# A change to a kernel

A Trainium2 kernel in raw Bass. Each change is traced through the code before it is run; then its result is given, and at the end why.

## The inputs

From the reference program:

~~~python
kernel_name = 'mk_perceiver_d4_seqx_r4_e7b688'
~~~

The reference program's inputs, by name, type and shape:

~~~text
x: float32 [32, 32, 256]
ctx_1024: float32 [32, 257, 256]
mask_BxS2_ff1: float32 [32, 257]
L0_xattn_wq: float32 [256, 256]
L0_xattn_wk: float32 [256, 256]
L0_xattn_wv: float32 [256, 256]
L0_xattn_ln_gamma: float32 [256]
L0_xattn_ln_beta: float32 [256]
L0_xattn_dense_w: float32 [256, 256]
L0_xattn_dense_b: float32 [256]
L0_attn_W_Q: float32 [256, 256]
L0_attn_W_K: float32 [256, 256]
L0_attn_W_V: float32 [256, 256]
L0_attn_W_O: float32 [256, 256]
L0_ffn_scale: float32 [256]
L0_ffn_centroids: float32 [8, 256]
L0_ffn_up_w: float32 [8, 256, 1024]
L0_ffn_down_w: float32 [8, 512, 256]
L1_xattn_ln_g: float32 [256]
L1_xattn_ln_b: float32 [256]
L1_xattn_cln_g: float32 [256]
L1_xattn_cln_b: float32 [256]
L1_xattn_Wq: float32 [256, 1024]
L1_xattn_Wkv: float32 [256, 128]
L1_xattn_Wo: float32 [1024, 256]
L1_xattn_Wff1: float32 [256, 2048]
L1_xattn_Wff2: float32 [1024, 256]
L1_attn_W_attn: float32 [1536, 256]
L1_attn_W_proj: float32 [256, 1024]
L1_ffn_gate_w: float32 [8, 256]
L1_ffn_gate_b: float32 [8]
L1_ffn_w1: float32 [8, 256, 1024]
L1_ffn_b1: float32 [8, 1024]
L1_ffn_w3: float32 [8, 256, 1024]
L1_ffn_b3: float32 [8, 1024]
L1_ffn_w2: float32 [8, 512, 256]
L1_ffn_b2: float32 [8, 256]
L1_ffn_sw1: float32 [256, 1024]
L1_ffn_sb1: float32 [1024]
L1_ffn_sw3: float32 [256, 1024]
L1_ffn_sb3: float32 [1024]
L1_ffn_sw2: float32 [512, 256]
L1_ffn_sb2: float32 [256]
L2_xattn_Wq: float32 [256, 256]
L2_xattn_bq: float32 [256]
L2_xattn_Wk: float32 [256, 256]
L2_xattn_bk: float32 [256]
L2_xattn_Wv: float32 [256, 256]
L2_xattn_bv: float32 [256]
L2_xattn_Wo: float32 [256, 256]
L2_xattn_bo: float32 [256]
L2_attn_w_q: float32 [256, 256]
L2_attn_w_k: float32 [256, 64]
L2_attn_w_v: float32 [256, 64]
L2_attn_w_o: float32 [256, 256]
L2_ffn_gate_w: float32 [8, 256]
L2_ffn_expert_w: float32 [8, 256, 256]
L3_xattn_Wq: float32 [256, 512]
L3_xattn_Wkv: float32 [256, 1024]
L3_xattn_Wout: float32 [512, 256]
L3_xattn_gm: float32 [256]
L3_xattn_bm: float32 [256]
L3_xattn_gl: float32 [256]
L3_xattn_bl: float32 [256]
L3_attn_Wq: float32 [256, 256]
L3_attn_Wk: float32 [256, 256]
L3_attn_Wv: float32 [256, 256]
L3_attn_gq: float32 [16]
L3_attn_gk: float32 [16]
L3_attn_Wo: float32 [256, 256]
L3_attn_bo: float32 [256]
L3_attn_ln_w: float32 [256]
L3_attn_ln_b: float32 [256]
L3_ffn_Wg: float32 [256, 6]
L3_ffn_bg: float32 [6]
L3_ffn_W1: float32 [6, 256, 512]
L3_ffn_b1: float32 [6, 512]
L3_ffn_W2: float32 [6, 512, 256]
L3_ffn_b2: float32 [6, 256]
~~~

## The kernel

This version passes the check below. Parts that the changes do not touch are left out, as marked.

~~~python
from contextlib import ExitStack
import concourse.bass as bass
import numpy as np
from concourse import mybir
F32 = mybir.dt.float32
ALU = mybir.AluOpType
ACT = mybir.ActivationFunctionType
AX = mybir.AxisListType
P = 128
B, S, D = 32, 32, 256
CTX = 257
NT = B * S // P
C = D // P
# ... lines 14 to 22 left out
        self.H = self.sb("H", [P, NT, D])
        self.HT = self.sb("HT", [P, C, NT * P])
        self.weights = [self.sb("weights0", [P, 6400]), self.sb("weights1", [P, 10880])]
        self.ident = self.sb("ident", [P, P])
# ... lines 27 to 35 left out
        self.PS = es.enter_context(nc.psum_tensor("PS", [P, 8, 512], F32))
        self.consts_in = self.sem("consts_in")
# ... lines 38 to 46 left out
    def sb(self, name, shape, es=None):
        return (es or self.es).enter_context(self.nc.sbuf_tensor(name, shape, F32))
    def sem(self, name):
        self.sems.append(self.nc.alloc_semaphore(name=name))
        return self.sems[-1]
# ... lines 52 to 84 left out
        self.sem, self.n, self.i = core.sem(name), 0, None
# ... lines 86 to 100 left out
        self.core = core
# ... lines 102 to 125 left out
        self.core = core
# ... lines 127 to 135 left out
        for half in range(2):
# ... lines 137 to 142 left out
    def scalar(self, act, dst, scale=None, bias=None):
        c, nc, n = self.core, self.core.nc, self.uses["act"]
        self.uses["act"] += 1
        for half in range(2):
# ... lines 147 to 155 left out
    def vector(self, dve, dst, scale=None, bias=None):
        c, nc, n = self.core, self.core.nc, self.uses["dve"]
        self.uses["dve"] += 1
        for half in range(2):
# ... lines 160 to 171 left out
def bcast(ap, axis, n):
    shape = list(ap.shape)
    shape.insert(axis, n)
    return ap.unsqueeze(axis).to_broadcast(shape)
class SelfAttention:
    def __init__(self, core, es, name, kind, scale):
        self.core, self.name, self.kind, self.scale = core, name, kind, scale
        sb = lambda n, shape: core.sb(f"{name}_{n}", shape, es)
        sem = lambda n: core.sem(f"{name}_{n}")
        self.Q, self.K, self.V = (sb(n, [P, NT, D]) for n in "QKV")
        self.QT, self.KT = (sb(n, [P, C, NT * P]) for n in ("QT", "KT"))
        self.spread = [sb(f"spread{i}", [P, C, TB, 8, S]) for i in range(2)]
        self.scores = [sb(f"scores{i}", [P, 16, S]) for i in range(2)]
        self.probs = [sb(f"probs{i}", [P, 16, S]) for i in range(2)]
        self.probsT = [sb(f"probsT{i}", [P, 16, S]) for i in range(2)]
        self.top = [sb(f"top{i}", [P, 16]) for i in range(2)]
        self.factor = sb("factor", [P, NT, 16])
        self.qk_done, self.v_done = sem("qk_done"), sem("v_done")
        self.qk_copied, self.v_copied = sem("qk_copied"), sem("v_copied")
# ... lines 191 to 197 left out
        nc, PS = self.core.nc, self.core.PS
# ... lines 199 to 210 left out
        nc, PS = self.core.nc, self.core.PS
# ... lines 212 to 216 left out
        nc, PS = self.core.nc, self.core.PS
# ... lines 218 to 234 left out
        nc, PS = self.core.nc, self.core.PS
# ... lines 236 to 258 left out
        nc, PS = self.core.nc, self.core.PS
# ... lines 260 to 279 left out
        nc, PS, step = self.core.nc, self.core.PS, self.core.dve_step
# ... lines 281 to 316 left out
        nc, PS = self.core.nc, self.core.PS
# ... lines 318 to 325 left out
    def output_vector(self, dve, bias=None):
        nc, PS, X = self.core.nc, self.core.PS, self.core.X
# ... lines 328 to 344 left out
def at_least(eng, sem, value):
    if not isinstance(value, int) or value > 0:
        eng.wait_ge(sem, value)
class Experts:
    def __init__(self, core, es, name, layer, kind, n, width):
        self.core, self.name, self.kind, self.n, self.layer, self.width = core, name, kind, n, layer, width
        sb = lambda x, shape: core.sb(f"{name}_{x}", shape, es)
        sem = lambda x: core.sem(f"{name}_{x}")
        self.pairs = 2 if kind == "swiglu" else 1
        self.per_half = 4 * self.pairs
        self.hidden = [sb(f"hidden{i}", [P, 4, 512]) for i in range(2)]
        self.side = [sb(f"side{i}", [P, 512]) for i in range(2)]
# ... lines 357 to 361 left out
        self.up_done, self.side_done = sem("up_done"), sem("side_done")
        self.hidden_done, self.down_done, self.summed = sem("hidden_done"), sem("down_done"), sem("summed")
# ... lines 364 to 424 left out
        nc, PS, w = self.core.nc, self.core.PS, self.slots[slot]
# ... lines 426 to 443 left out
        nc, PS = self.core.nc, self.core.PS
# ... lines 445 to 455 left out
    def step_scalar(self, e, slot):
        nc, PS, act, w = self.core.nc, self.core.PS, self.act, self.slots[slot]
        for u in range(2 * self.per_half):
# ... lines 459 to 464 left out
            elif self.kind == "gelu":
                if u % self.per_half == 0:
                    at_least(act, self.down_done, e * 8 + (4 * half - 4))
                nc.scalar.activation(self.hidden[half][:, m, :], PS[:, bank, :], ACT.Gelu,
                                     bias=w["b1"][:, m:m + 1]).then_inc(self.hidden_done, 1)
            else:
# ... lines 471 to 474 left out
                if pair == 0:
# ... lines 476 to 478 left out
                    nc.scalar.activation(self.sigmoid[u // 2 % 2][:], self.gated[u // 2 % 2][:], ACT.Sigmoid,
                                         scale=1.702).then_inc(self.sigmoid_done, 1)
# ... lines 481 to 491 left out
    def units(self, e, slot, half):
        nc, PS, dve, w, step = self.core.nc, self.core.PS, self.dve, self.slots[slot], self.core.dve_step
# ... lines 494 to 519 left out
        nc, PS, dve = self.core.nc, self.core.PS, self.dve
# ... lines 521 to 537 left out
    nc, PS, n = core.nc, core.PS, wg.shape[2]
# ... lines 539 to 544 left out
        self.core, self.n = core, n
        self.gateT = core.sb(f"{name}_gateT", [n, NT * P], es)
        self.flipped, self.copied, self.done, self.added = (core.sem(f"{name}_bias_{x}") for x in ("flipped", "copied", "done", "added"))
    def tensor(self, pe, gate, gate_done, b2):
        nc, PS = self.core.nc, self.core.PS
# ... lines 550 to 560 left out
        nc, PS, X = self.core.nc, self.core.PS, self.core.X
# ... lines 562 to 566 left out
def exists(b):
    return not isinstance(b, int) or b < B
# ... lines 569 to 583 left out
        self.core = core
# ... lines 585 to 652 left out
def l0_cross(core, load_next):
    nc, PS, norm, flip, dve_step = core.nc, core.PS, core.norm, core.flip, core.dve_step
# ... lines 655 to 665 left out
    with ExitStack() as es:
        sb = lambda name, shape: core.sb("l0x_" + name, shape, es)
        ctxT = [sb(f"ctxT{i}", [P, C, CTX]) for i in range(2)]
# ... lines 669 to 820 left out
        def _(dve):
# ... lines 822 to 845 left out
            def keys_values(k_rows, v_rows, psum, scale, em_cols):
                n = psum.shape[1]
                for h in range(n):
                    nc.vector.tensor_scalar(scale[:, 2 * h + 1:2 * h + 2], scale[:, 2 * h + 1:2 * h + 2],
                                            em_cols[:, h, 1:2], None, ALU.mult)
                    last = nc.vector.scalar_tensor_tensor(k_rows[:, h, :], psum[:, h, 0, :], scale[:, 2 * h:2 * h + 1],
                                                          gamma[0:psum.shape[0], :], ALU.mult, ALU.mult)
                dve_step(dve, last)
                for h in range(n):
                    nc.vector.scalar_tensor_tensor(v_rows[:, h, :, 0:P], psum[:, h, 1, :].rearrange("p (c d) -> p c d", c=C),
                                                   scale[:, 2 * h + 1:2 * h + 2],
                                                   gamma[0:psum.shape[0], :].rearrange("p (c d) -> p c d", c=C), ALU.mult, ALU.mult)
                    nc.vector.tensor_copy(v_rows[:, h, :, P:RW], bcast(em_cols[:, h, :], 1, C))
                dve_step(dve, nc.vector.tensor_tensor(k_rows, k_rows, bcast(beta[0:psum.shape[0], :], 1, n), ALU.add))
                return nc.vector.tensor_scalar(k_rows, k_rows, 0.0, 1e-6, ALU.max, ALU.add)
# ... lines 861 to 869 left out
            def prepare(b, j):
                dve.wait_ge(std_done, b + 2)
                dve_step(dve, nc.vector.reciprocal(rstd[j][:], std[j][:]))
                nc.vector.tensor_scalar(vr_one[j][:], vr_left[:], core.ident[0:B, bass.ds(b, 1)], None, ALU.mult)
                keys_values(kp[j][:], vr[j][:], PS[:, 2 * j:2 * j + 2, :].rearrange("p t (k d) -> p t k d", k=2), rstd[j][:],
                            em[:, b, :, :]).then_inc(kv_ready, 1)
# ... lines 876 to 913 left out
def l0_self(core, load_next):
# ... lines 915 to 918 left out
    with ExitStack() as es:
# ... lines 920 to 927 left out
        def _(pe):
            pe.wait_ge(core.consts_in, 16)
# ... lines 930 to 969 left out
def l0_feed_forward(core, load_next):
    nc, PS, norm, flip, dve_step = core.nc, core.PS, core.norm, core.flip, core.dve_step
    E = EXPERTS[2][0]
    w = core.arena(2)
    cent, scale, number = w.take(C, E), w.take(C), w.take(E)
    with ExitStack() as es:
        ex = Experts(core, es, "l0f", 2, "glu", *EXPERTS[2])
        sb = lambda n, shape: core.sb("l0f_" + n, shape, es)
# ... lines 978 to 991 left out
        def _(pe):
            pe.wait_ge(core.consts_in, 16)
# ... lines 994 to 996 left out
            for t in range(NT):
                for c in range(C):
                    tok = slice(t * P, (t + 1) * P)
# ... lines 1000 to 1006 left out
        def _(act):
# ... lines 1008 to 1013 left out
            nc.scalar.activation(size[:], size[:], ACT.Sqrt, bias=core.eps6, scale=1.0 / D).then_inc(rooted, 1)
            act.wait_ge(core.weights_in[2], 16)
            flip.scalar(act, XT, scale)
            ex.scalar(act)
        @block.vector
        def _(dve):
# ... lines 1020 to 1030 left out
            flip.vector(dve, XT, scale)
# ... lines 1032 to 1041 left out
def l1_cross(core, load_next):
    nc, PS, norm, flip, dve_step, cn = core.nc, core.PS, core.norm, core.flip, core.dve_step, core.ctx_norm
    HB = 8
    DH = 64
    w = core.arena(3)
    wq, wkv, wo = w.take(C, HB * P), w.take(C, 3 * DH), w.take(HB, D)
    ff1, ff2 = w.take(C, 2 * HB * P), w.take(HB, D)
    ln_g, ln_b, cln_g, cln_b = w.take(C), w.take(C), w.take(C), w.take(C)
    scale = DH ** -0.5
    U = 4
    with ExitStack() as es:
        sb = lambda n, shape: core.sb("l1x_" + n, shape, es)
        two = lambda n, shape: [sb(f"{n}{i}", shape) for i in range(2)]
# ... lines 1055 to 1070 stand in the diff
        pv_done, out_copied, out_done = sem("pv_done"), sem("out_copied"), sem("out_done")
        block = es.enter_context(nc.Block())
        @block.sync
# ... lines 1074 to 1079 stand in the diff
                    sp.dma_start(ctx[j][:], core.dram["ctx"][2 * i + (j + 2), 0:2 * P, :].rearrange("(h p) d -> p h d", p=P)).then_inc(cn.slot_in[j], 16)
# ... lines 1081 to 1094 stand in the diff
            pe.wait_ge(core.weights_in[3], 16)
            flip.tensor(pe, core.H, normed_done, 0)
            flip.ready(pe, "pe")
            for n in range(2 * HB):
                o, half = n // 2, n % 2
# ... lines 1100 to 1105 left out
            for n in range(2 * HB):
                m, half = n // 2, n % 2
                if n >= 2:
                    pe.wait_ge(hidden_done, n - 1)
                for g in range(2):
                    for c in range(C):
                        done = nc.tensor.matmul(PS[:, 2 * (n % 2) + g, :], ff1[:, c, (g * HB + m) * P:(g * HB + m + 1) * P],
                                                core.HT[:, c, half * 512:(half + 1) * 512], start=(c == 0), stop=(c == 1))
                done.then_inc(up_done, 1)
            pe.wait_ge(hidden_done, 2 * HB)
            pe.wait_ge(q_copied, 2 * HB)
            for t in range(NT):
                if t >= 3:
                    pe.wait_ge(ff_added, t - 2)
                for m in range(HB):
                    done = nc.tensor.matmul(PS[:, 4 + t % 3, 0:D], hidden[:, m, t * P:(t + 1) * P], ff2[:, m, :], start=(m == 0), stop=(m == HB - 1))
# ... lines 1122 to 1198 stand in the diff
                                            wo[:, m, :], start=(m == 0), stop=(m == HB - 1))
                if t % 2:
                    done.then_inc(out_done, 1)
        @block.scalar
        def _(act):
# ... lines 1204 to 1208 left out
            for n in range(2 * HB):
                o, half = n // 2, n % 2
                act.wait_ge(q_done, n + 1)
                nc.scalar.copy(QT[:, o, half * 512:(half + 1) * 512], PS[:, 4 + n % 4, :]).then_inc(q_copied, 1)
            for n in range(2 * HB):
# ... lines 1214 to 1228 stand in the diff
                    done = nc.scalar.activation(probs[j][:, u, :], PS[:, u, 0:CTX], ACT.Exp, bias=top[j][:, u:u + 1], scale=scale,
                                                accum_out=total[j][:, u:u + 1])
# ... lines 1231 to 1253 stand in the diff
            over_batches(act, first, turn, last)
        @block.vector
        def _(dve):
            dve.wait_ge(core.x_in, 16)
            norm.vector(dve, core.X, core.H, rows_done)
            dve.wait_ge(rows_done, NT)
            norm.vector(dve, core.H, core.H, normed_done)
            dve.wait_ge(core.weights_in[3], 16)
            flip.vector(dve, core.HT, ln_g, ln_b)
            if not cn.computed:
                cn.vector_stats(dve, ctx)
# ... lines 1265 to 1271 stand in the diff
            if not cn.computed:
                cn.vector_finish(dve)
            for c in range(C):
                done = nc.vector.tensor_scalar(last_cols[:, c, :], cn.lastT[:, c, :], cln_g[:, c:c + 1], cln_b[:, c:c + 1], ALU.mult, ALU.add)
# ... lines 1276 to 1294 stand in the diff
                nc.vector.tensor_scalar(top[j][:], top[j][:], -scale, None, ALU.mult).then_inc(top_done, 1)
            def weights(b, j):
                dve.wait_ge(exps_done, b + 1)
                dve_step(dve, nc.vector.reciprocal(total[j][:], total[j][:]))
                for u in range(U):
                    done = nc.vector.tensor_scalar(probs[j][:, u, :], probs[j][:, u, :], total[j][:, u:u + 1], None, ALU.mult)
# ... lines 1301 to 1326 stand in the diff
            for n in range(NT // 2):
                dve.wait_ge(out_done, n + 1)
                x = core.X[:, 2 * n:2 * n + 2, :]
                nc.vector.tensor_tensor(x, PS[:, 4 + n, :].rearrange("p (t d) -> p t d", t=2), x, ALU.add)
        cn.loads, cn.computed = cn.loads + B // 2 * (1 if cn.computed else 2), True
def l1_self(core, load_next):
    nc, PS, norm, flip, dve_step = core.nc, core.PS, core.norm, core.flip, core.dve_step
    SETS, HEADS, DH = 4, 16, D // 16
    QB = SETS * C
# ... lines 1336 to 1339 left out
    scale = DH ** -0.5
    with ExitStack() as es:
        sb = lambda n, shape: core.sb("l1a_" + n, shape, es)
        two = lambda n, shape: [sb(f"{n}{i}", shape) for i in range(2)]
        sem = lambda n: core.sem("l1a_" + n)
        QT, KT = sb("QT", [P, QB, NT * P]), sb("KT", [P, C, NT * P])
        V = sb("V", [P, NT, HEADS // 2, 2, 2, DH])
        spread = two("spread", [P, C, TB, 8, S])
        scores, probsT = two("scores", [P, HEADS, S]), two("probsT", [P, HEADS, SETS, S])
        probs = [sb(f"probs{i}", [P, HEADS, S]) for i in range(3)]
        top, total = two("top", [P, HEADS]), two("total", [P, HEADS])
        rowsT = sb("rowsT", [P, C, SETS, TB, S])
        rows_done, zeros_set, qk_done, v_done = sem("rows_done"), sem("zeros_set"), sem("qk_done"), sem("v_done")
        qk_act, qk_dve, v_copied = sem("qk_act"), sem("qk_dve"), sem("v_copied")
# ... lines 1354 to 1361 left out
        def _(pool):
            nc.gpsimd.memset(V[:], 0.0).then_inc(zeros_set, 1)
# ... lines 1364 to 1375 left out
            for n in range(UNITS):
                pool.wait_ge(total_done, n + 1)
                p = probs[n % 3][:]
# ... lines 1379 to 1382 left out
        def _(pe):
            pe.wait_ge(core.consts_in, 16)
# ... lines 1385 to 1387 left out
            for n in range(C + QB):
                weight, at = (wk, n * P) if n < C else (wq, (n - C) * P)
# ... lines 1390 to 1396 left out
            for t in range(NT):
# ... lines 1398 to 1400 left out
                if t % 2:
                    done.then_inc(v_done, 1)
            pe.wait_ge(v_copied, NT // 2)
# ... lines 1404 to 1447 left out
        def _(act):
# ... lines 1449 to 1451 left out
            for n in range(C + QB):
                act.wait_ge(qk_done, 2 * n + 1)
                dst = KT[:, n, :] if n < C else QT[:, n - C, :]
                nc.scalar.copy(dst[:, 0:512], PS[:, 4 + 2 * (n % 2), :]).then_inc(qk_act, 1)
            for n in range(UNITS + SETS):
                t, g = n // SETS, n % SETS
                if n < UNITS:
# ... lines 1459 to 1461 left out
                    nc.scalar.activation(probs[n % 3][:], scores[n % 2][:], ACT.Exp, scale=scale).then_inc(exps_done, 1)
# ... lines 1463 to 1469 left out
        def _(dve):
# ... lines 1471 to 1478 left out
            for j in range(NT // 2):
                dve.wait_ge(v_done, j + 1)
# ... lines 1481 to 1483 left out
                done.then_inc(v_copied, 1)
# ... lines 1485 to 1488 left out
            for n in range(UNITS + SETS + 2):
# ... lines 1490 to 1507 left out
                if 2 <= n <= UNITS + 1:
# ... lines 1509 to 1512 left out
                    nc.vector.transpose(probsT[m // SETS % 2][:, :, m % SETS, :], probs[m % 3][:]).then_inc(probsT_done, 1)
# ... lines 1514 to 1521 left out
def l1_feed_forward(core, load_next):
    nc, PS, norm, flip, dve_step = core.nc, core.PS, core.norm, core.flip, core.dve_step
    E = EXPERTS[5][0] - 1
    w = core.arena(5)
    wg, bg, b2, number = w.take(C, E), w.take(E), w.take(D), w.take(E)
    with ExitStack() as es:
        ex = Experts(core, es, "l1f", 5, "swiglu", *EXPERTS[5])
        bias = OutputBias(core, es, "l1f", E + 1)
        sb = lambda n, shape: core.sb("l1f_" + n, shape, es)
# ... lines 1531 to 1541 left out
        def _(pe):
            pe.wait_ge(core.consts_in, 16)
# ... lines 1544 to 1547 left out
            bias.tensor(pe, gate, weighed, b2)
# ... lines 1549 to 1558 left out
        def _(dve):
# ... lines 1560 to 1579 left out
            bias.vector(dve)
            ex.vector(dve, core.X, gate)
def l2_cross(core, load_next):
    nc, PS, norm, flip, dve_step = core.nc, core.PS, core.norm, core.flip, core.dve_step
# ... lines 1584 to 1589 left out
    scale = 16.0 ** -0.5
    U = 4
    with ExitStack() as es:
        sb = lambda n, shape: core.sb("l2x_" + n, shape, es)
        two = lambda n, shape: [sb(f"{n}{i}", shape) for i in range(2)]
        sem = lambda n: core.sem("l2x_" + n)
        QT, AT = sb("QT", [P, C, NT * P]), sb("AT", [P, C, NT * P])
        ctxT, spread, kT = two("ctxT", [P, C, CTX]), two("spread", [P, C, 8, S]), two("kT", [P, C, CTX])
        V, V_last = two("V", [P, 2, D]), two("V_last", [U, U, 64])
        last_rows, V_last_all = sb("last_rows", [B, D]), sb("V_last_all", [U, B, U, 64])
        probs, probsT, probsT_last = two("probs", [P, U, CTX]), two("probsT", [P, 2, U * P]), two("probsT_last", [U, P])
        top, total, own_out = two("top", [P, U]), two("total", [P, U]), sb("own_out", [P, C, 4, S])
        rows_done, q_done, q_copied = sem("rows_done"), sem("q_done"), sem("q_copied")
        ctx_in = [sem("ctx_in0"), sem("ctx_in1")]
        spread_done, k_done, v_done, k_copied, v_copied = (sem(n) for n in ("spread_done", "k_done", "v_done", "k_copied", "v_copied"))
# ... lines 1605 to 1611 stand in the diff
        @block.sync
        def _(sp):
            for j in range(2):
                sp.dma_start(ctxT[j][:], core.dram["ctxT"][j]).then_inc(ctx_in[j], 16)
            load_next(sp)
            sp.wait_ge(last_rows_done, 1)
            sp.dma_start(last_v_dram, last_rows[:]).then_inc(last_stored, 16)
            sp.wait_ge(last_stored, 16)
            sp.wait_ge(zeros_set, 1)
            for u in range(U):
                sp.dma_start(V_last_all[u:u + 1, :, u, :], last_v_dram[:, u * 64:(u + 1) * 64].unsqueeze(0)).then_inc(last_placed, 16)
            with sp.Fori(0, B // 2 - 1) as i:
                for j in range(2):
                    sp.wait_ge(k_done, 2 * i + (j + 1))
                    sp.dma_start(ctxT[j][:], core.dram["ctxT"][2 * i + (j + 2)]).then_inc(ctx_in[j], 16)
        @block.gpsimd
        def _(pool):
            nc.gpsimd.memset(V_last_all[:], 0.0).then_inc(zeros_set, 1)
            pool.wait_ge(core.weights_in[6], 16)
            pool.wait_ge(q_copied, 4)
            def prepare(b, j):
                at_least(pool, sim_done, b - 1)
                for c in range(C):
                    last = nc.gpsimd.tensor_tensor(spread[j][:, c], bcast(QT[:, c, bass.ds(b * S, S)], 1, 8), bcast(head_of, 2, S), ALU.mult)
                last.then_inc(spread_done, 1)
                at_least(pool, pv_done, b - 1)
                nc.gpsimd.tensor_copy(V_last[j][:].unsqueeze(1), V_last_all[:, bass.ds(b, 1), :, :]).then_inc(V_last_done, 1)
            pool.wait_ge(last_placed, 16 * U)
            prepare(0, 0)
            prepare(1, 1)
            with pool.Fori(0, B // 2 - 1) as i:
                for j in range(2):
                    prepare(2 * i + (j + 2), j)
        @block.tensor
        def _(pe):
            pe.wait_ge(core.consts_in, 16)
# ... lines 1648 to 1658 left out
            last.then_inc(last_v_done, 1)
            def keys_values(b, j):
                pe.wait_ge(ctx_in[j], 8 * b + (16 - 8 * j))
                for half in range(2):
                    for c in range(C):
                        last = nc.tensor.matmul(PS[:, 5, half * D:(half + 1) * D], ctxT[j][:, c, half * P:(half + 1) * P], wv[:, c, :], start=(c == 0), stop=(c == 1))
                last.then_inc(v_done, 1)
                for o in range(C):
                    for c in range(C):
                        last = nc.tensor.matmul(PS[:, 4 + 2 * o, 0:CTX], wk[:, c, o * P:(o + 1) * P], ctxT[j][:, c, :], start=(c == 0), stop=(c == 1))
                last.then_inc(k_done, 1)
            def sim(b, j):
                pe.wait_ge(spread_done, b + 1)
                for u in range(U):
                    c = u // 2
                    last = nc.tensor.matmul(PS[:, u, 0:CTX], spread[j][:, c, 4 * (u % 2):4 * (u % 2) + 4, :].rearrange("p h q -> p (h q)"),
                                            kT[j][:, c, :], start=True, stop=True)
                last.then_inc(sim_done, 1)
            def flip_probs(b, j):
# ... lines 1678 to 1681 left out
                nc.tensor.transpose(PS[0:U, 6, 3 * P:4 * P], probs[j][:, :, 2 * P], core.ident[:]).then_inc(pt_done, 1)
            def weigh(b, j):
                pe.wait_ge(pt_copied_act, b + 1)
                pe.wait_ge(pt_copied_dve, b + 1)
                pe.wait_ge(V_last_done, b + 1)
                pe.wait_ge(own_done, b + 1)
                for c in range(C):
                    for par in range(2):
                        u = 2 * c + par
                        out = PS[64 * par:64 * (par + 1), 7, c * P:(c + 1) * P]
                        for half in range(2):
                            nc.tensor.matmul(out, V[j][:, half, u * 64:(u + 1) * 64], probsT[j][:, half, u * P:(u + 1) * P], start=(half == 0), stop=False)
                        last = nc.tensor.matmul(out, V_last[j][:, u, :], probsT_last[j][:], start=False, stop=True)
                last.then_inc(pv_done, 1)
            def first():
                pe.wait_ge(q_copied, 4)
                for b in range(2):
                    if b:
                        pe.wait_ge(v_copied, b)
                        pe.wait_ge(k_copied, b)
                    keys_values(b, b)
                pe.wait_ge(k_copied, 1)
                sim(0, 0)
            def turn(b, j):
                pe.wait_ge(v_copied, b + 2)
                pe.wait_ge(k_copied, b + 2)
# ... lines 1708 to 1724 left out
        def _(act):
# ... lines 1726 to 1729 left out
            for n in range(4):
                o, half = n // 2, n % 2
                act.wait_ge(q_done, n + 1)
                nc.scalar.activation(QT[:, o, half * 512:(half + 1) * 512], PS[:, n, :], ACT.Identity, bias=bq[:, o:o + 1]).then_inc(q_copied, 1)
            def copy_keys(b, j):
                act.wait_ge(k_done, b + 1)
                for o in range(C):
                    done = nc.scalar.activation(kT[j][:, o, :], PS[:, 4 + 2 * o, 0:CTX], ACT.Identity, bias=bk[:, o:o + 1])
                done.then_inc(k_copied, 1)
            def exps(b, j):
                act.wait_ge(top_done, b + 1)
                for u in range(U):
                    done = nc.scalar.activation(probs[j][:, u, :], PS[:, u, 0:CTX], ACT.Exp, bias=top[j][:, u:u + 1], scale=scale,
                                                accum_out=total[j][:, u:u + 1])
                done.then_inc(exps_done, 1)
            def copy_probs(b, j):
                act.wait_ge(pt_done, b + 1)
                nc.scalar.copy(probsT[j][:, 0, :], PS[:, 4, :]).then_inc(pt_copied_act, 1)
# ... lines 1748 to 1758 left out
        def _(dve):
# ... lines 1760 to 1763 left out
            dve.wait_ge(last_v_done, 1)
            nc.vector.tensor_tensor(last_rows[:], PS[0:B, 7, 0:D], bv[0:B, :], ALU.add).then_inc(last_rows_done, 1)
            dve.sem_inc(own_done, 1)
            def copy_values(b, j):
                dve.wait_ge(v_done, b + 1)
                at_least(dve, pv_done, b - 1)
                nc.vector.tensor_tensor(V[j][:], PS[:, 5, :].rearrange("p (k d) -> p k d", k=2), bcast(bv, 1, 2), ALU.add).then_inc(v_copied, 1)
            def tops(b, j):
                dve.wait_ge(sim_done, b + 1)
                dve_step(dve, nc.vector.reduce_max(top[j][:], PS[:, 0:U, 0:CTX], AX.X))
                nc.vector.tensor_scalar(top[j][:], top[j][:], -scale, None, ALU.mult).then_inc(top_done, 1)
# ... lines 1775 to 1780 left out
            def copy_probs(b, j):
                dve.wait_ge(pt_done, b + 1)
# ... lines 1783 to 1884 left out
def l2_feed_forward(core, load_next):
    nc, PS, norm, flip, dve_step = core.nc, core.PS, core.norm, core.flip, core.dve_step
    E = 8
# ... lines 1888 to 1890 left out
        sb = lambda n, shape: core.sb("l2f_" + n, shape, es)
# ... lines 1892 to 1944 left out
def l3_cross(core, load_next):
    nc, PS, norm, flip, cn = core.nc, core.PS, core.norm, core.flip, core.ctx_norm
    dve_step, pool_step = core.dve_step, core.pool_step
    HEADS, DH = 8, 64
    M = HEADS // 2
    KEYS, REST = CTX + S, CTX + S - 2 * P
# ... lines 1951 to 1954 left out
    scale = DH ** 0.5
    with ExitStack() as es:
        sb = lambda n, shape: core.sb("l3x_" + n, shape, es)
        two = lambda n, shape: [sb(f"{n}{i}", shape) for i in range(2)]
        sem = lambda n: core.sem("l3x_" + n)
        QT = OT = sb("QT", [P, M, NT * P])
        QW = sb("QW", [P, C, HEADS, NT * P])
        last_cols, last_rows = sb("last_cols", [P, C, B]), sb("last_rows", [B, D])
        ctx, hat, tokens = two("ctx", [P, 2, D]), two("hat", [P, 2, D]), two("tokens", [P, 2, D])
        keysT, queries = two("keysT", [P, C, KEYS]), two("queries", [P, C, HEADS * S])
        probs, probsT = two("probs", [P, 2, KEYS]), two("probsT", [P, 2, HEADS * S])
# ... lines 1966 to 1974 left out
        last_done, hat_done, ctx_flipped, ctxT_copied = sem("last_done"), sem("hat_done"), sem("ctx_flipped"), sem("ctxT_copied")
        prep_done, tokens_done, sim_done, top_done = sem("prep_done"), sem("tokens_done"), sem("sim_done"), sem("top_done")
        exps_done, probs_done, pt_done, pt_act, pt_dve = (sem(n) for n in ("exps_done", "probs_done", "pt_done", "pt_act", "pt_dve"))
        pv_done, px_copied, out_done, out_act, out_dve, proj_done = (sem(n) for n in ("pv_done", "px_copied", "out_done", "out_act", "out_dve", "proj_done"))
        tile = lambda b: core.dram["ctx"][b, 0:2 * P, :].rearrange("(h p) d -> p h d", p=P)
        before = 16 * (cn.loads + (0 if cn.computed else B // 2))
# ... lines 1981 to 2016 left out
        def _(pool):
# ... lines 2018 to 2021 left out
            def prepare(b, j):
                at_least(pool, sim_done, b - 1)
                nc.gpsimd.tensor_copy(queries[j][:].rearrange("p c (h q) -> p c h q", q=S), QW[:, :, :, bass.ds(b * S, S)])
                nc.gpsimd.tensor_copy(keysT[j][:, :, 2 * P:2 * P + S], core.HT[:, :, bass.ds(b * S, S)])
                nc.gpsimd.tensor_copy(keysT[j][:, :, KEYS - 1:KEYS], last_cols[:, :, bass.ds(b, 1)]).then_inc(prep_done, 1)
# ... lines 2027 to 2043 left out
        def _(pe):
# ... lines 2045 to 2069 left out
            def flip_context(b, j):
                pe.wait_ge(hat_done, b + 1)
                at_least(pe, ctxT_copied, b)
                for c in range(C):
                    for half in range(2):
                        done = nc.tensor.transpose(PS[:, 6, (2 * c + half) * P:(2 * c + half + 1) * P], hat[j][:, half, c * P:(c + 1) * P], core.ident[:])
                done.then_inc(ctx_flipped, 1)
            def sim(b, j):
                pe.wait_ge(ctxT_copied, b + 1)
                pe.wait_ge(prep_done, b + 1)
                for u in range(2):
                    for c in range(C):
                        done = nc.tensor.matmul(PS[:, 2 * j + u, 0:KEYS], queries[j][:, c, u * P:(u + 1) * P], keysT[j][:, c, :],
                                                start=(c == 0), stop=(c == 1))
                done.then_inc(sim_done, 1)
# ... lines 2085 to 2091 left out
            def weigh(b, j):
                pe.wait_ge(pt_act, b + 1)
                pe.wait_ge(pt_dve, b + 1)
                pe.wait_ge(tokens_done, b + 1)
                pe.wait_ge(rest_in[j], 16 * b + (32 - 16 * j))
                pe.wait_ge(px_copied, b + 1)
                for c in range(C):
                    out = PS[:, 7, c * 2 * P:(c + 1) * 2 * P]
                    for half in range(2):
                        nc.tensor.matmul(out, tokens[j][:, half, c * P:(c + 1) * P], probsT[j][:, half, :], start=(half == 0), stop=False)
                    done = nc.tensor.matmul(out, rest[j][:, c * P:(c + 1) * P], probsT_rest[j], start=False, stop=True)
                done.then_inc(pv_done, 1)
# ... lines 2104 to 2139 left out
        def _(act):
# ... lines 2141 to 2162 left out
            def copy_context(b, j):
                act.wait_ge(ctx_flipped, b + 1)
                at_least(act, sim_done, b - 1)
                for c in range(C):
                    done = nc.scalar.activation(keysT[j][:, c, 0:2 * P], PS[:, 6, c * 2 * P:(c + 1) * 2 * P], ACT.Identity,
                                                bias=bm[:, c:c + 1], scale=gm[:, c:c + 1])
                done.then_inc(ctxT_copied, 1)
            def exps(b, j):
                act.wait_ge(top_done, b + 1)
                for u in range(2):
                    done = nc.scalar.activation(probs[j][:, u, :], PS[:, 2 * j + u, 0:KEYS], ACT.Exp, bias=top[j][:, u:u + 1], scale=scale,
                                                accum_out=total[j][:, u:u + 1])
                done.then_inc(exps_done, 1)
# ... lines 2176 to 2223 left out
            def tops(b, j):
                dve.wait_ge(sim_done, b + 1)
                dve_step(dve, nc.vector.reduce_max(top[j][:], PS[:, 2 * j:2 * j + 2, 0:KEYS], AX.X))
                nc.vector.tensor_scalar(top[j][:], top[j][:], -scale, None, ALU.mult).then_inc(top_done, 1)
# ... lines 2228 to 2348 left out
def l3_feed_forward(core, load_next):
    nc, PS, norm, flip, dve_step = core.nc, core.PS, core.norm, core.flip, core.dve_step
    E = EXPERTS[11][0]
# ... lines 2352 to 2355 left out
        bias = OutputBias(core, es, "l3f", E)
        sb = lambda n, shape: core.sb("l3f_" + n, shape, es)
# ... lines 2358 to 2428 left out
        core = Core(nc, es, dram)
# ... lines 2430 to 2478 left out
    wkv = a["L1_xattn_Wkv"]
# ... lines 2480 to 2532 left out
~~~

## The check

Each version is built for the chip and then run in the instruction-level simulator with its race detector on. The run must end, and the outputs must be finite and agree with the reference within bounds. A version can fail by a data race, a semaphore race, a deadlock, NaN or inf, wrong values, a read of memory that it has not written, or a refusal by the build. The simulator fills memory that was never written with NaN and refuses most reads of bytes that still belong to an earlier tile.

## Change 1, to the kernel above

~~~diff
--- before.py
+++ after.py
@@ -1055,16 +1055,20 @@
         sem = lambda n: core.sem("l1x_" + n)
         QT = sb("QT", [P, HB, NT * P])
         hidden = AT = sb("AT", [P, HB, NT * P])
-        side = two("side", [P, 512])
+        side = [core.H[:, 2 * i:2 * i + 2, :].rearrange("p t d -> p (t d)") for i in range(2)]
         last_cols = sb("last_cols", [P, C, B])
         ctx, ctx_n, ctxT = two("ctx", [P, 2, D]), two("ctx_n", [P, 2, D]), two("ctxT", [P, C, CTX])
-        queries, kT, V, V_last = two("queries", [P, HB, S]), two("kT", [P, CTX]), two("V", [P, 2, DH]), two("V_last", [1, DH])
-        probs, probsT, probsT_last = two("probs", [P, U, CTX]), two("probsT", [P, 2, U * P]), two("probsT_last", [1, U * P])
+        queries, kT, V, V_last = two("queries", [P, HB, S]), two("kT", [P, CTX]), two("V", [P, 2, DH]), two("V_last", [U, U, DH])
+        last_rows, V_last_all = sb("last_rows", [B, DH]), sb("V_last_all", [U, B, DH])
+        probs, probsT, probsT_last = two("probs", [P, U, CTX]), two("probsT", [P, 2, U * P]), two("probsT_last", [U, P])
         top, total = two("top", [P, U]), two("total", [P, U])
         cn.allocate(es, "l1x")
         rows_done, normed_done, q_done, q_copied = sem("rows_done"), sem("normed_done"), sem("q_done"), sem("q_copied")
         up_done, side_done, hidden_done, ff_done, ff_added = (sem(n) for n in ("up_done", "side_done", "hidden_done", "ff_done", "ff_added"))
-        last_cols_done, ctx_normed, ctx_flipped, ctxT_act, ctxT_dve = (sem(n) for n in ("last_cols_done", "ctx_normed", "ctx_flipped", "ctxT_act", "ctxT_dve"))
+        last_cols_done, ctx_normed, ctx_flipped, ctxT_copied = (sem(n) for n in ("last_cols_done", "ctx_normed", "ctx_flipped", "ctxT_copied"))
+        last_v_done, last_rows_done, last_stored = sem("last_v_done"), sem("last_rows_done"), sem("last_stored")
+        last_placed = sem("last_placed")
+        last_v_dram = nc.dram_tensor("l1x_last_v_dram", (B, DH), F32).ap()
         queries_done, k_done, v_done, k_copied, v_copied = (sem(n) for n in ("queries_done", "k_done", "v_done", "k_copied", "v_copied"))
         sim_done, top_done, exps_done, probs_done = (sem(n) for n in ("sim_done", "top_done", "exps_done", "probs_done"))
         pt_done, pt_copied_act, pt_copied_dve = sem("pt_done"), sem("pt_copied_act"), sem("pt_copied_dve")
@@ -1074,6 +1078,11 @@
         def _(sp):
             cn.load(sp, ctx)
             load_next(sp)
+            sp.wait_ge(last_rows_done, 1)
+            sp.dma_start(last_v_dram, last_rows[:]).then_inc(last_stored, 16)
+            sp.wait_ge(last_stored, 16)
+            for u in range(U):
+                sp.dma_start(V_last_all[u:u + 1, :, :], last_v_dram.unsqueeze(0)).then_inc(last_placed, 16)
             with sp.Fori(0, B // 2 - 1) as i:
                 for j in range(2):
                     sp.wait_ge(ctx_normed, 2 * i + (j + 1))
@@ -1081,14 +1090,20 @@
         @block.gpsimd
         def _(pool):
             pool.wait_ge(q_copied, 2 * HB)
-            def copy_queries(b, j):
+            pool.wait_ge(last_cols_done, 1)
+            pool.wait_ge(last_placed, 16 * U)
+            pool.wait_ge(core.consts_in, 16)
+            def prepare(b, j):
                 at_least(pool, sim_done, b - 1)
-                nc.gpsimd.tensor_copy(queries[j][:], QT[:, :, bass.ds(b * S, S)]).then_inc(queries_done, 1)
-            copy_queries(0, 0)
-            copy_queries(1, 1)
+                at_least(pool, pv_done, b - 1)
+                nc.gpsimd.tensor_copy(queries[j][:], QT[:, :, bass.ds(b * S, S)])
+                nc.gpsimd.tensor_tensor(V_last[j][:], V_last_all[:, bass.ds(b, 1), :].to_broadcast([U, U, DH]), bcast(core.ident[0:U, 0:U], 2, DH), ALU.mult)
+                nc.gpsimd.tensor_copy(ctxT[j][:, :, 2 * P:CTX], last_cols[:, :, bass.ds(b, 1)]).then_inc(queries_done, 1)
+            prepare(0, 0)
+            prepare(1, 1)
             with pool.Fori(0, B // 2 - 1) as i:
                 for j in range(2):
-                    copy_queries(2 * i + (j + 2), j)
+                    prepare(2 * i + (j + 2), j)
         @block.tensor
         def _(pe):
             pe.wait_ge(core.consts_in, 16)
@@ -1122,77 +1137,80 @@
                 done.then_inc(ff_done, 1)
             if not cn.computed:
                 cn.tensor(pe)
+            pe.wait_ge(ff_added, NT)
+            pe.wait_ge(last_cols_done, 1)
+            for c in range(C):
+                done = nc.tensor.matmul(PS[0:B, 6, 0:DH], last_cols[:, c, :], wkv[:, c, P:P + DH], start=(c == 0), stop=(c == 1))
+            done.then_inc(last_v_done, 1)
             def flip_context(b, j):
                 pe.wait_ge(ctx_normed, b + 1)
-                at_least(pe, ctxT_act, b)
-                at_least(pe, ctxT_dve, b)
                 for c in range(C):
                     for half in range(2):
-                        done = nc.tensor.transpose(PS[:, 4 + c, half * P:(half + 1) * P], ctx_n[j][:, half, c * P:(c + 1) * P], core.ident[:])
+                        done = nc.tensor.transpose(PS[:, 5, (2 * c + half) * P:(2 * c + half + 1) * P], ctx_n[j][:, half, c * P:(c + 1) * P], core.ident[:])
                 done.then_inc(ctx_flipped, 1)
             def keys_values(b, j):
-                pe.wait_ge(ctxT_act, b + 1)
-                pe.wait_ge(ctxT_dve, b + 1)
-                at_least(pe, k_copied, b)
-                at_least(pe, v_copied, b)
+                pe.wait_ge(ctxT_copied, b + 1)
+                pe.wait_ge(queries_done, b + 1)
+                for half in range(2):
+                    for c in range(C):
+                        done = nc.tensor.matmul(PS[:, 6, half * DH:(half + 1) * DH], ctxT[j][:, c, half * P:(half + 1) * P], wkv[:, c, P:P + DH], start=(c == 0), stop=(c == 1))
+                done.then_inc(v_done, 1)
                 for c in range(C):
-                    done = nc.tensor.matmul(PS[:, 6, 0:CTX], wkv[:, c, 0:P], ctxT[j][:, c, :], start=(c == 0), stop=(c == 1))
+                    done = nc.tensor.matmul(PS[:, 4, 0:CTX], wkv[:, c, 0:P], ctxT[j][:, c, :], start=(c == 0), stop=(c == 1))
                 done.then_inc(k_done, 1)
-                for half in range(3):
-                    out = PS[:, 7, half * DH:(half + 1) * DH] if half < 2 else PS[0:1, 7, 2 * DH:3 * DH]
-                    for c in range(C):
-                        done = nc.tensor.matmul(out, ctxT[j][:, c, half * P:min((half + 1) * P, CTX)], wkv[:, c, P:P + DH], start=(c == 0), stop=(c == 1))
-                done.then_inc(v_done, 1)
-            def sim(b, j, units):
-                for u in units:
+            def sim(b, j):
+                pe.wait_ge(queries_done, b + 1)
+                for u in (0, 2, 1, 3):
                     rows = slice(DH * (u // 2), DH * (u // 2) + DH)
                     done = nc.tensor.matmul(PS[:, u, 0:CTX], queries[j][rows, 4 * (u % 2):4 * (u % 2) + 4, :].rearrange("p h q -> p (h q)"),
                                             kT[j][rows, :], start=True, stop=True)
-                return done
+                done.then_inc(sim_done, 1)
             def flip_probs(b, j):
                 pe.wait_ge(probs_done, b + 1)
-                for half in range(2):
+                for half in (1, 0):
                     for u in range(U):
-                        nc.tensor.transpose(PS[:, half, u * P:(u + 1) * P], probs[j][:, u, half * P:(half + 1) * P], core.ident[:])
-                for u in range(U):
-                    done = nc.tensor.transpose(PS[0:1, 2, u * P:(u + 1) * P], probs[j][:, u, 2 * P:CTX], core.ident[:])
-                done.then_inc(pt_done, 1)
+                        nc.tensor.transpose(PS[:, 4 + half, u * P:(u + 1) * P], probs[j][:, u, half * P:(half + 1) * P], core.ident[:])
+                nc.tensor.transpose(PS[0:U, 6, 3 * P:4 * P], probs[j][:, :, 2 * P], core.ident[:]).then_inc(pt_done, 1)
             def weigh(b, j):
                 pe.wait_ge(pt_copied_act, b + 1)
                 pe.wait_ge(pt_copied_dve, b + 1)
-                pe.wait_ge(v_copied, b + 1)
-                for par in range(2):
-                    out = PS[DH * par:DH * (par + 1), 3, 0:2 * P]
-                    cols = slice(par * 2 * P, (par + 1) * 2 * P)
-                    for half in range(2):
-                        nc.tensor.matmul(out, V[j][:, half, :], probsT[j][:, half, cols], start=(half == 0), stop=False)
-                    done = nc.tensor.matmul(out, V_last[j][:], probsT_last[j][:, cols], start=False, stop=True)
+                pe.wait_ge(out_copied, b + 1)
+                for n in range(2):
+                    for key in range(3):
+                        for par in range(2):
+                            u = 2 * par + n
+                            value, weight = ((V[j][:, key, :], probsT[j][:, key, u * P:(u + 1) * P]) if key < 2 else
+                                             (V_last[j][:, u, :], probsT_last[j][:]))
+                            done = nc.tensor.matmul(PS[DH * par:DH * (par + 1), 7, n * P:(n + 1) * P], value, weight, start=(key == 0), stop=(key == 2))
                 done.then_inc(pv_done, 1)
             def first():
-                pe.wait_ge(ff_added, NT)
-                pe.wait_ge(last_cols_done, 1)
                 flip_context(0, 0)
+                pe.wait_ge(ctxT_copied, 1)
+                flip_context(1, 1)
+                pe.wait_ge(last_rows_done, 1)
                 keys_values(0, 0)
-                flip_context(1, 1)
+                pe.wait_ge(ctxT_copied, 2)
+                flip_context(2, 0)
+                pe.wait_ge(v_copied, 1)
                 pe.wait_ge(k_copied, 1)
-                pe.wait_ge(queries_done, 1)
-                sim(0, 0, range(U)).then_inc(sim_done, 1)
+                keys_values(1, 1)
+                sim(0, 0)
             def turn(b, j):
-                keys_values(b + 1, 1 - j)
+                pe.wait_ge(v_copied, b + 2)
+                pe.wait_ge(k_copied, b + 2)
+                pe.wait_ge(ctxT_copied, b + 3 if exists(b + 2) else B)
                 flip_probs(b, j)
+                sim(b + 1, 1 - j)
+                weigh(b, j)
+                if exists(b + 3):
+                    flip_context(b + 3, 1 - j)
                 if exists(b + 2):
-                    flip_context(b + 2, j)
-                weigh(b, j)
-                pe.wait_ge(k_copied, b + 2)
-                pe.wait_ge(queries_done, b + 2)
-                sim(b + 1, 1 - j, range(3))
-                pe.wait_ge(out_copied, b + 1)
-                sim(b + 1, 1 - j, [3]).then_inc(sim_done, 1)
+                    keys_values(b + 2, j)
             def last(b, j):
                 flip_probs(b, j)
                 weigh(b, j)
             over_batches(pe, first, turn, last)
-            pe.wait_ge(out_copied, B)
+            pe.wait_ge(out_copied, B + 1)
             for t in range(NT):
                 for m in range(HB):
                     done = nc.tensor.matmul(PS[:, 4 + t // 2, (t % 2) * D:(t % 2 + 1) * D], AT[:, m, t * P:(t + 1) * P],
@@ -1214,15 +1232,18 @@
                 act.wait_ge(up_done, n + 1)
                 if n >= 2:
                     act.wait_ge(hidden_done, n - 1)
-                nc.scalar.activation(side[n % 2][:], PS[:, 2 * (n % 2) + 1, :], ACT.Silu).then_inc(side_done, 1)
+                nc.scalar.activation(side[n % 2], PS[:, 2 * (n % 2) + 1, :], ACT.Silu).then_inc(side_done, 1)
             if not cn.computed:
                 cn.scalar(act)
             def copy_context(b, j):
                 act.wait_ge(ctx_flipped, b + 1)
-                nc.scalar.activation(ctxT[j][:, 0, 0:2 * P], PS[:, 4, 0:2 * P], ACT.Identity, bias=cln_b[:, 0:1], scale=cln_g[:, 0:1]).then_inc(ctxT_act, 1)
+                at_least(act, k_done, b - 1)
+                for c in range(C):
+                    done = nc.scalar.activation(ctxT[j][:, c, 0:2 * P], PS[:, 5, c * 2 * P:(c + 1) * 2 * P], ACT.Identity, bias=cln_b[:, c:c + 1], scale=cln_g[:, c:c + 1])
+                done.then_inc(ctxT_copied, 1)
             def copy_keys(b, j):
                 act.wait_ge(k_done, b + 1)
-                nc.scalar.copy(kT[j][:], PS[:, 6, 0:CTX]).then_inc(k_copied, 1)
+                nc.scalar.copy(kT[j][:], PS[:, 4, 0:CTX]).then_inc(k_copied, 1)
             def exps(b, j):
                 act.wait_ge(top_done, b + 1)
                 for u in range(U):
@@ -1231,23 +1252,27 @@
                 done.then_inc(exps_done, 1)
             def copy_probs(b, j):
                 act.wait_ge(pt_done, b + 1)
-                nc.scalar.copy(probsT[j][:, 0, :], PS[:, 0, :]).then_inc(pt_copied_act, 1)
+                nc.scalar.copy(probsT[j][:, 0, :], PS[:, 4, :]).then_inc(pt_copied_act, 1)
             def copy_out(b, j):
                 act.wait_ge(pv_done, b + 1)
-                nc.scalar.copy(AT[:, :, bass.ds(b * S, S)], PS[:, 3, 0:2 * P].rearrange("p (m q) -> p m q", m=HB)).then_inc(out_copied, 1)
+                nc.scalar.copy(AT[:, :, bass.ds(b * S, S)], PS[:, 7, 0:2 * P].rearrange("p (m q) -> p m q", m=HB)).then_inc(out_copied, 1)
             def first():
                 act.wait_ge(ff_done, NT)
+                act.sem_inc(out_copied, 1)
                 copy_context(0, 0)
+                copy_context(1, 1)
                 copy_keys(0, 0)
-                copy_context(1, 1)
+                copy_context(2, 0)
+                copy_keys(1, 1)
                 exps(0, 0)
             def turn(b, j):
-                copy_keys(b + 1, 1 - j)
                 copy_probs(b, j)
+                exps(b + 1, 1 - j)
+                copy_out(b, j)
+                if exists(b + 3):
+                    copy_context(b + 3, 1 - j)
                 if exists(b + 2):
-                    copy_context(b + 2, j)
-                copy_out(b, j)
-                exps(b + 1, 1 - j)
+                    copy_keys(b + 2, j)
             def last(b, j):
                 copy_probs(b, j)
                 copy_out(b, j)
@@ -1265,7 +1290,7 @@
             for n in range(2 * HB):
                 m, half = n // 2, n % 2
                 dve.wait_ge(side_done, n + 1)
-                nc.vector.tensor_tensor(hidden[:, m, half * 512:(half + 1) * 512], PS[:, 2 * (n % 2), :], side[n % 2][:], ALU.mult).then_inc(hidden_done, 1)
+                nc.vector.tensor_tensor(hidden[:, m, half * 512:(half + 1) * 512], PS[:, 2 * (n % 2), :], side[n % 2], ALU.mult).then_inc(hidden_done, 1)
             for t in range(NT):
                 dve.wait_ge(ff_done, t + 1)
                 nc.vector.tensor_tensor(core.X[:, t, :], PS[:, 4 + t % 3, 0:D], core.X[:, t, :], ALU.add).then_inc(ff_added, 1)
@@ -1276,19 +1301,18 @@
             done.then_inc(last_cols_done, 1)
             dve.wait_ge(last_cols_done, 1)
             before = 16 * (cn.loads + (0 if cn.computed else B // 2))
+            dve.wait_ge(last_v_done, 1)
+            nc.vector.tensor_copy(last_rows[:], PS[0:B, 6, 0:DH]).then_inc(last_rows_done, 1)
             def norm_context(b, j):
+                at_least(dve, ctx_flipped, b - 1)
                 dve.wait_ge(cn.slot_in[j], 8 * b + (before + 16 - 8 * j))
                 for h in range(2):
                     done = nc.vector.tensor_scalar(ctx_n[j][:, h, :], ctx[j][:, h, :], cn.rstd[:, b, h:h + 1], cn.shift[:, b, h:h + 1], ALU.mult, ALU.add)
                 done.then_inc(ctx_normed, 1)
-            def copy_context(b, j):
-                dve.wait_ge(ctx_flipped, b + 1)
-                nc.vector.tensor_copy(ctxT[j][:, :, 2 * P:CTX], last_cols[:, :, bass.ds(b, 1)])
-                nc.vector.tensor_scalar(ctxT[j][:, 1, 0:2 * P], PS[:, 5, 0:2 * P], cln_g[:, 1:2], cln_b[:, 1:2], ALU.mult, ALU.add).then_inc(ctxT_dve, 1)
             def copy_values(b, j):
                 dve.wait_ge(v_done, b + 1)
-                nc.vector.tensor_copy(V[j][:].rearrange("p h d -> p (h d)"), PS[:, 7, 0:2 * DH])
-                nc.vector.tensor_copy(V_last[j][:], PS[0:1, 7, 2 * DH:3 * DH]).then_inc(v_copied, 1)
+                at_least(dve, pv_done, b - 1)
+                nc.vector.tensor_copy(V[j][:].rearrange("p h d -> p (h d)"), PS[:, 6, 0:2 * DH]).then_inc(v_copied, 1)
             def tops(b, j):
                 dve.wait_ge(sim_done, b + 1)
                 dve_step(dve, nc.vector.reduce_max(top[j][:], PS[:, 0:U, 0:CTX], AX.X))
@@ -1301,26 +1325,24 @@
                 done.then_inc(probs_done, 1)
             def copy_probs(b, j):
                 dve.wait_ge(pt_done, b + 1)
-                nc.vector.tensor_copy(probsT[j][:, 1, :], PS[:, 1, :])
-                nc.vector.tensor_copy(probsT_last[j][:], PS[0:1, 2, :]).then_inc(pt_copied_dve, 1)
+                nc.vector.tensor_copy(probsT[j][:, 1, :], PS[:, 5, :])
+                nc.vector.tensor_copy(probsT_last[j][:], PS[0:U, 6, 3 * P:4 * P]).then_inc(pt_copied_dve, 1)
             def first():
                 norm_context(0, 0)
                 norm_context(1, 1)
-                copy_context(0, 0)
+                norm_context(2, 0)
                 copy_values(0, 0)
-                copy_context(1, 1)
+                copy_values(1, 1)
                 tops(0, 0)
-                norm_context(2, 0)
                 weights(0, 0)
             def turn(b, j):
-                copy_values(b + 1, 1 - j)
                 copy_probs(b, j)
-                if exists(b + 2):
-                    copy_context(b + 2, j)
-                tops(b + 1, 1 - j)
                 if exists(b + 3):
                     norm_context(b + 3, 1 - j)
+                tops(b + 1, 1 - j)
                 weights(b + 1, 1 - j)
+                if exists(b + 2):
+                    copy_values(b + 2, j)
             def last(b, j):
                 copy_probs(b, j)
             over_batches(dve, first, turn, last, lambda i: dve_step.enter(i, 4), dve_step.leave)
@@ -1605,7 +1627,7 @@
         sim_done, top_done, exps_done, probs_done = sem("sim_done"), sem("top_done"), sem("exps_done"), sem("probs_done")
         last_v_done, last_rows_done, last_placed, V_last_done = sem("last_v_done"), sem("last_rows_done"), sem("last_placed"), sem("V_last_done")
         zeros_set, last_stored = sem("zeros_set"), sem("last_stored")
-        last_v_dram = nc.dram_tensor("last_v_dram", (B, D), F32).ap()
+        last_v_dram = nc.dram_tensor("l2x_last_v_dram", (B, D), F32).ap()
         pt_done, pt_copied_act, pt_copied_dve = sem("pt_done"), sem("pt_copied_act"), sem("pt_copied_dve")
         pv_done, own_done, at_done, out_done = (sem(n) for n in ("pv_done", "own_done", "at_done", "out_done"))
         block = es.enter_context(nc.Block())
~~~

### Trace

1. The hunks, in order.
 - Allocation: `side` becomes two 512-column views of `core.H`. `V_last` is [4,4,64] and `probsT_last` [4,128]. `last_rows`, `V_last_all`, a DRAM scratch and five semaphores are new; `ctxT_act` and `ctxT_dve` go.
 - Sync: stores `last_rows`, then loads it back four times into `V_last_all`.
 - Pool: `prepare` writes `queries`, `V_last` and column 256 of `ctxT`.
 - PE: a `last_v` matmul in bank 6, context flips in bank 5, K in 4, V in 6, flipped probs in 4/5/6, and output in 7; order is new.
 - ACT: copies both halves of the context, gives `out_copied` one initial increment, new order.
 - DVE: copies `last_rows`, loses `copy_context`, new order.
 - l2: the DRAM tensor is renamed.

2. Does `side` in H destroy something still needed? H is read by `flip.tensor`. ACT writes `side[0]` after `act.wait_ge(up_done, n + 1)`; that increment sits on a PE matmul issued after all flips, and matmuls complete in program order. The view is 2*256 = 512 contiguous columns. Reuse at n>=2 waits `hidden_done` n-1. Whether `cn` touches H is left out.

3. The last value row. PE waits `ff_added` 8 and `last_cols_done`, then writes PS[0:32, 6, 0:64]. DVE waits `last_v_done`, copies, and increments `last_rows_done`. PE writes bank 6 again in `keys_values(0,0)`, behind `pe.wait_ge(last_rows_done, 1)`. Sync waits for `last_rows_done`, then for `last_stored` 16 before reading the DRAM back, so store and load are ordered by a full completion. Four loads of [1,32,64] land on partitions 0..3; Pool waits 64, the full sum of all four, so no partial count can satisfy it.

4. Shapes of `V_last`. `V_last_all[:, ds(b,1), :]` is [4,1,64], broadcast to [4,4,64]; the identity corner is [4,4,64] after `bcast(..., 2, DH)`. The product holds v_b only where partition equals u. The probs transpose takes [128,4] to [4,128]. The matmul with K=4, `V_last[:, u, :]` [4,64] against [4,128], therefore adds v_b times the probabilities of unit u. All operands are SBUF, legal for Pool. `consts_in` is waited for before the identity is read.

5. Head order in the output. Old: par took columns of u = 2par, 2par+1. New: u = 2*par + n goes to partitions 64par and columns n*128, the same place. `AT` receives it through the unchanged rearrange. Context: transpose writes (2c+half)*P and ACT reads c*2P..(c+1)*2P with gain c. These agree.

6. Accumulation groups in bank 7. For each n, par 0 and par 1 are open together. They lie on partitions 0-63 and 64-127, different quadrants, and the Trainium skill's PSUM page says a `first_mm` clears only the quadrants written. Group n=1 starts after n=0 has ended, so cleared bits cost nothing. V halves in bank 6 run one after another too.

7. The start, by hand. PE flip(0) waits `ctx_normed` 1. ACT copies, `ctxT_copied`=1, flip(1). keys(0) needs `queries_done` 1: Pool needs `last_placed` 64, which needs only sync and DVE, both past. ACT copy_context(1), copy_keys(0); PE flip(2) waits `ctxT_copied` 2 and `ctx_normed` 3. DVE norm(2) needs `ctx_flipped` 1 and the reload, which sync issues after `ctx_normed` 1. Sync now passes `last_rows_done` first, set before norm(0). Then keys(1) needs v_copied 1, k_copied 1 and queries_done 2; DVE copies V(0), and Pool's prepare(1) has no positive wait. sim(0) follows with k_copied 1. No cycle.

8. Turn b=0. PE waits v_copied 2, k_copied 2, ctxT_copied 3; all come from `first`. flip_probs(0) writes banks 5, 4, 6, whose readers (context 2, K 1, V 1) have finished by those three waits. sim(1) overwrites banks 0-3 after `probs_done` 1, hence after exps(0) and tops(0). weigh(0) needs out_copied 1, from `act.sem_inc`. flip(3) writes bank 5 after weigh waited `pt_copied_dve`. keys(2) writes banks 4 and 6 after both pt waits, and needs queries_done 3: Pool prepare(2) waits sim_done 1 and pv_done 1, both already issued. Closed.

9. Middle turn b=10, for the other engines. ACT: copy_probs(10), exps(11) on top_done 12, copy_out(10), copy_context(13) on k_done 12, copy_keys(12) on k_done 13. DVE: copy_probs(10), norm(13) on ctx_flipped 12, tops(11), weights(11), copy_values(12) on v_done 13 and pv_done 11. PE order flip_probs(10), sim(11), weigh(10), flip(13), keys(12) supplies each in turn. Nothing waits on a later item of its own chain.

10. Overwrites without the removed waits. Is `kT[0]` rewritten by copy_keys(12) while sim(10) reads it? sim(10) was issued in turn 9, before keys(12), and k_done 13 proves it. `ctxT[j]` columns 0:256 wait k_done b-1, which follows the V matmuls as well. Column 256 waits sim_done b-1, issued after keys(b-2). `ctx_n` now waits ctx_flipped b-1. `V[j]` and `V_last[j]` wait pv_done b-1. `probsT[j]` is written after pt_done b+1, later than weigh(b-2). `probs` is rewritten by exps(b+1) after pt_done b+1, later than flip_probs(b-1).

11. Visibility of Pool's first two writes: only the third instruction increments. Each Q7 core works strictly in order and the instruction completes when all eight cores have, so the increment follows all three.

12. The end. b=29: ctxT_copied 32, keys(31) issued. b=30: waits 32 on v, k and B=32; no keys or flips. last(31): out_copied must be 32 = 1+31. Final wait B+1 = 33 = 1+32. Bank 7 and AT are complete, and banks 4-6 were drained by the pt waits. AT's first write waits ff_done 8, so `hidden` is no longer read.

13. `dve_step.enter(i, 4)`: each turn has one step in tops and one in weights, so two turns still give 4.

14. Space. Bytes per partition: side -4096, V_last +1536, last_rows +256, V_last_all +8192, probsT_last -3072, net +2816. The l1x tensors printed sum to 111224. Those of l3x in the passing kernel: QT 16384, QW 65536, ctx/hat/tokens 12288, last 1280, keysT 4624, queries 4096, probs 4624, probsT 4096, already 112928 before its hidden ones. Core tensors are shared, so l1x stays the smaller on printed lines. `cn.allocate`'s size is left out. Three more semaphores net; the total is not visible.

15. Weighing. No fault was found. The riskiest new access is bank 5, shared between context flips and flipped probs; `pe.wait_ge(ctxT_copied, b + 3 ...)` closes one side and weigh's `pt_copied_dve` wait the other. What remains uncertain is hidden `cn` code and the semaphore count. The forecast is that the version passes.

Verdict before the run: it passes the check (chance of passing: 88 in 100).

### Result

The version passed the check.

## Why change 1 passed

A near version failed with a data race:

~~~text
PsumBankConflict: PSUM bank conflict (core 0): PE WRITE(PS) and the earlier Activation READ(PS) both use PSUM bank 5, partitions 0-31, and nothing orders them: the earlier instruction is Activation instruction #331 and engine PE is only synchronized with Activation instructions through #329.
Prior Instruction I-4026 : ACT Activation out=[dt.float32@l1x_ctxT1_set+257:[[514, 128], [1, 256]]] in=[dt.float32@PS_set+2816:[[4096, 128], [1, 256]], dt.float32@weights1_set+10631:[[10880, 128], [1, 1]], dt.float32@weights1_set+10629:[[10880, 128], [1, 1]], 0] func=ActivationFunctionType.Identity  update:S[l1x_ctxT_copied]++1
[cut]
~~~

From that version to this one:

~~~diff
--- before.py
+++ after.py
@@ -1176,12 +1176,11 @@
                 pe.wait_ge(pt_copied_dve, b + 1)
                 pe.wait_ge(out_copied, b + 1)
-                for half in range(2):
-                    for par in range(2):
-                        nc.tensor.matmul(PS[DH * par:DH * (par + 1), 7, 0:2 * P], V[j][:, half, :], probsT[j][:, half, par * 2 * P:(par + 1) * 2 * P],
-                                         start=(half == 0), stop=False)
                 for n in range(2):
-                    for par in range(2):
-                        done = nc.tensor.matmul(PS[DH * par:DH * (par + 1), 7, n * P:(n + 1) * P], V_last[j][:, 2 * par + n, :], probsT_last[j][:],
-                                                start=False, stop=True)
+                    for key in range(3):
+                        for par in range(2):
+                            u = 2 * par + n
+                            value, weight = ((V[j][:, key, :], probsT[j][:, key, u * P:(u + 1) * P]) if key < 2 else
+                                             (V_last[j][:, u, :], probsT_last[j][:]))
+                            done = nc.tensor.matmul(PS[DH * par:DH * (par + 1), 7, n * P:(n + 1) * P], value, weight, start=(key == 0), stop=(key == 2))
                 done.then_inc(pv_done, 1)
             def first():
@@ -1191,4 +1190,5 @@
                 pe.wait_ge(last_rows_done, 1)
                 keys_values(0, 0)
+                pe.wait_ge(ctxT_copied, 2)
                 flip_context(2, 0)
                 pe.wait_ge(v_copied, 1)
~~~

Bank 5 was the easiest place to break. Each `flip_context` now writes all 512 columns of it, for both parities of `b`, and the diff drops the `ctxT_act` and `ctxT_dve` waits from that function. Each call must therefore be covered by a wait that PE has passed before it. In `first`, ACT's `copy_context(1, 1)` reads bank 5 while PE goes on to `keys_values(0, 0)`. Of ACT's context copies, that call waits only for `ctxT_copied` 1, and its `queries_done` 1 comes from Pool, so PE is ordered behind `copy_context(0, 0)` alone. `ctx_normed` 3 does not help, because `norm_context(2, 0)` needs only `ctx_flipped` 1 and the reload. The line `pe.wait_ge(ctxT_copied, 2)` before `flip_context(2, 0)` closes the gap.

The near version lacks that line; the other lines that differ write only bank 7. Its message names the ACT read at `PS_set+2816`, which is 5*512 + 256, into `l1x_ctxT1_set+257`: the c=1 copy of `copy_context(1, 1)`. It is Activation #331, and PE was synchronized through #329, likely the last copy of context 0. The PE writer is not named; likely it is `flip_context(2, 0)`.

In the turns, `pe.wait_ge(ctxT_copied, b + 3 if exists(b + 2) else B)` orders the earlier context copy, and `pt_copied_dve` orders the probs copy, before the next flip.

The PSUM page gives the deciding rule: two engines must not touch one bank and quadrant at once. The message reports that nothing orders the two accesses.

On a chip. No chip run of this version is shown, and a pass in the simulator leaves that open.

The trace in hindsight. The forecast was right. Step 7 decided it: "flip(2) waits `ctxT_copied` 2" is the line the near version lacks. The step used it to look for a cycle and never asked what it protects in bank 5, and step 15 named the turn's waits instead of this one. The sums of 2816, 111224 and 112928 bytes recount correctly, as does 33 = 1 + 32. Steps 2 and 14 leaned on left-out `cn` code, and step 13 on the unseen body of `dve_step.enter`. The pass settles for the build and simulator that space, the semaphore count and these hidden parts hold.

To carry over. When double-banked PSUM staging is merged into one bank and the waits move from the helper to its callers, list every call, prologue included, and find for each the wait that covers the previous reader of that bank.
